# A change to a kernel

A Trainium2 kernel in raw Bass. Each change is traced through the code before it is run; then its result is given, and at the end why.

## The inputs

The reference program's inputs, by name, type and shape:

~~~text
x: float32 [32, 256, 128]
adj: float32 [32, 256, 256]
L0_gnn_w_se: float32 [3, 128]
L0_gnn_b_se: float32 [3]
L0_gnn_conv1_w: float32 [128, 128, 1]
L0_gnn_bn1_g: float32 [128]
L0_gnn_bn1_b: float32 [128]
L0_gnn_bn1_m: float32 [128]
L0_gnn_bn1_v: float32 [128]
L0_gnn_conv2_w: float32 [128, 128, 17]
L0_gnn_bn2_g: float32 [128]
L0_gnn_bn2_b: float32 [128]
L0_gnn_bn2_m: float32 [128]
L0_gnn_bn2_v: float32 [128]
L0_gnn_w_msg: float32 [128, 128]
L0_gnn_b_msg: float32 [128]
L0_gnn_w_ih: float32 [384, 256]
L0_gnn_b_ih: float32 [384]
L0_gnn_w_hh: float32 [384, 128]
L0_gnn_b_hh: float32 [384]
L1_gnn_eps: float32 [1]
L1_gnn_W1: float32 [128, 256]
L1_gnn_b1: float32 [256]
L1_gnn_W2: float32 [256, 128]
L1_gnn_b2: float32 [128]
~~~

## The kernel

This version passes the check below. Parts that the changes do not touch are left out, as marked.

~~~python
import concourse.bass as bass
from concourse import mybir
from contextlib import ExitStack
F32 = mybir.dt.float32
F32R = mybir.dt.float32r
ALU = mybir.AluOpType
ACT = mybir.ActivationFunctionType
BN_EPS = 1e-5
LN_EPS = 1e-5
def build_program(nc, x, adj, w_se, b_se, conv1_w, bn1_g, bn1_b, bn1_m, bn1_v, conv2_w, bn2_g, bn2_b, bn2_m,
                  bn2_v, w_msg, b_msg, w_ih, b_ih, w_hh, b_hh, eps, W1, b1, W2, b2, out):
    B, N, D = x.shape
    HID = W1.shape[1]
    TAPS = conv2_w.shape[2]
    P = 128
    BP = 2
    PAIRS = B // BP
    QUADS = PAIRS // 2
    M = N // 2
    T = BP * N
    TILES = T // P
    PAD = TAPS // 2
    J = N // 4
    JP = J + 5
    HP = 4 * JP
# ... lines 26 to 28 left out
    HALF = 4 * J
    AHEAD = 3
    RING, NAT_RING, T_RING = 4, 3, 5
    SQ = 32
# ... lines 33 to 52 left out
    GATE_R, GATE_Z, GATE_N = range(3)
# ... lines 54 to 57 left out
    BN1, BN2, BIH, BHH, B1 = 0, 4, 8, 11, 14
    VECS = 16
# ... lines 60 to 62 left out
    with ExitStack() as ctx:
        def sb(name, shape, dt=F32):
            return ctx.enter_context(nc.sbuf_tensor(name, shape, dt))
        def sem(name):
            return ctx.enter_context(nc.semaphore(name))
        ps = ctx.enter_context(nc.psum_tensor("ps", [P, 8, 512], F32))
        CV, A1, DA, DB, GR, GNH, GNI, GZ = range(8)
        ident = sb("ident", [P, P])
        conv1_nat = sb("conv1_nat", [P, D])
        late = sb("late", [P, D * TAPS])
# ... lines 73 to 79 left out
        cols = sb("cols", [P, VECS])
# ... lines 81 to 88 left out
        gin2 = sb("gin2", [P, 2, D])
# ... lines 90 to 96 left out
        b_rs = sb("b_rs", [P, 1])
        b_zs = sb("b_zs", [P, 1])
# ... lines 99 to 102 left out
        b2_row = sb("b2_row", [P, D])
        diag = sb("diag", [P, P])
        minus_half = sb("minus_half", [P, 2 * TILES])
        ln_eps = sb("ln_eps", [P, 2 * TILES])
# ... lines 107 to 109 left out
        xT = [sb(f"xT{k}", [P, T]) for k in range(T_RING)]
# ... lines 111 to 114 left out
        last_y2 = g1[:, 0:T].rearrange("c (t f) -> c t f", f=D)
# ... lines 116 to 132 left out
        hidden = sb("hidden", [P, 2, T])
# ... lines 134 to 141 left out
        r_t = sb("r_t", [P, T])
        z_t = sb("z_t", [P, T])
        ghn = sb("ghn", [P, T])
        u = sb("u", [P, T])
        n_t = sb("n_t", [P, T])
        d = sb("d", [P, T])
        yT = sb("yT", [P, T])
        st = sb("st", [P, 2 * TILES, 6])
        mean = sb("mean", [P, 2 * TILES])
        half = sb("half", [P, 2 * TILES])
        sq = sb("sq", [P, 2 * TILES])
        var = sb("var", [P, 2 * TILES])
# ... lines 154 to 159 stand in the diff
        h_hi = sb("h_hi", [P, T], F32R)
        h_lo = sb("h_lo", [P, T], F32R)
        h_plain = v_t[:].rearrange("c v j -> c (v j)")[:, 0:T]
        ident_zero = sem("ident_zero")
        ident_ready = sem("ident_ready")
# ... lines 165 to 200 left out
        out_free = [sem(f"out_free{k}") for k in range(2)]
# ... lines 202 to 210 left out
        r_done = sem("r_done")
        z_done = sem("z_done")
        n_done = sem("n_done")
        y_turned = sem("y_turned")
        agg_done = sem("agg_done")
        hidden0_done = sem("hidden0_done")
        hidden1_done = sem("hidden1_done")
        gin_done = sem("gin_done")
# ... lines 219 to 223 left out
        exp_ready = sem("exp_ready")
# ... lines 225 to 228 left out
        ghn_ready = sem("ghn_ready")
        r_tanh = sem("r_tanh")
        z_tanh = sem("z_tanh")
        n_ready = sem("n_ready")
        x1_ready = sem("x1_ready")
        h_hi_ready = sem("h_hi_ready")
        h_copied = sem("h_copied")
        hidden_ready = sem("hidden_ready")
        out_ready = sem("out_ready")
# ... lines 238 to 252 left out
        u_done = sem("u_done")
        w_ready = sem("w_ready")
        e_ready = sem("e_ready")
        y_ready = sem("y_ready")
        last_d_ready = sem("last_d_ready")
        ln_stats = sem("ln_stats")
        ln_sums = sem("ln_sums")
        ln_terms = sem("ln_terms")
# ... lines 261 to 266 stand in the diff
        lr_built = sem("lr_built")
        d_ready = sem("d_ready")
# ... lines 269 to 274 stand in the diff
        def tile_range(piece):
            return range(2 * piece[0], 2 * (piece[0] + piece[1]))
        def columns_of(piece):
            return slice(N * piece[0], N * (piece[0] + piece[1]))
        def y_bank(n, piece):
            if piece == WHOLE:
                return A1 if n == PAIRS - 1 else GR
            return (GR, CV)[piece[0]]
        def agg_bank(n, piece):
            if piece == WHOLE:
                return GNH if n == PAIRS - 1 else A1
            return (GNI, GZ)[piece[0]]
        def hidden_psum(piece, h):
            if piece == WHOLE:
                return ps[:, DA + h, :]
            return ps[:, ((GNH, GR), (DA, DB))[piece[0]][h], 0:N]
# ... lines 291 to 307 stand in the diff
        assert sum(n for _, _, n in WAVES) == BLOCKS
        def wave_of(block_):
            return 1 + max(n for n, (_, first, _) in enumerate(WAVES) if first <= block_)
        STEPS = 6
        POINT_BANK = {minus(0): CV, plus(0): GNI, minus(1): GNH, plus(1): CV, minus(2): GNI, plus(2): CV, INF: GNH}
        def conv1_bank(k):
            if k < AHEAD:
                return GNI if k == 0 else GR
            return CV if k % 2 == 0 else GNI
        def out_tile(i):
            return out_nat[i % 2]
        block = ctx.enter_context(nc.Block())
        @block.sync
        def _(sp):
            def load_x(k):
                if k >= NAT_RING:
                    sp.wait_ge(x_turned, k - NAT_RING + 1)
                for at in range(P // SQ):
                    dst = x_sq[k % NAT_RING][at * SQ:(at + 1) * SQ].rearrange("n (r c) -> n r c", c=SQ)
                    sp.dma_start(dst, x_squares[k, at]).then_inc(x_loaded[k % NAT_RING], 16)
            def load_adj(i):
                if i >= 2:
                    sp.wait_ge(adj_turned, i - 1)
                for k in range(P // SQ):
                    for b in range(BP):
                        dst = adj_sq[i % 2][k * SQ:(k + 1) * SQ, b].rearrange("n t (r c) -> n t r c", c=SQ)
                        sp.dma_start(dst, adj_squares[i, k, :, b]).then_inc(adj_loaded[i % 2], 16)
            def store(i):
                sp.wait_ge(out_ready, i + 1)
                sp.dma_start(out_pairs[i], out_tile(i)[:].rearrange("p (b t) d -> p b t d", b=BP))\
                    .then_inc(out_free[i % 2], 16)
            load_x(0)
            sp.dma_start(conv1_nat[:], conv1_w.rearrange("o i k -> o (i k)")).then_inc(conv1_loaded, 16)
            for k, vector in enumerate((bn1_v, bn1_g, bn1_b, bn1_m)):
                sp.dma_start(vecs[BN1 + k:BN1 + k + 1, :], vector.unsqueeze(0)).then_inc(vecs_loaded, 16)
            load_x(1)
            sp.dma_start(msg_nat[:], w_msg).then_inc(msg_loaded, 16)
            sp.dma_start(se_nat[:], w_se).then_inc(msg_loaded, 16)
            load_x(2)
            sp.dma_start(hh_nat[:], w_hh.rearrange("(g o) i -> o g i", g=3)).then_inc(hh_loaded, 16)
            load_adj(0)
            sp.dma_start(ih_nat[:], w_ih.rearrange("(g o) i -> o g i", g=3)).then_inc(ih_loaded, 16)
            sp.dma_start(gin1[:], W1).then_inc(gin_loaded, 16)
            sp.dma_start(gin2[:], W2.rearrange("(h p) d -> p h d", h=2)).then_inc(gin_loaded, 16)
# ... lines 352 to 354 left out
            for i in range(PAIRS):
                if i + AHEAD + NAT_RING < PAIRS:
                    load_x(i + AHEAD + NAT_RING)
                if i + 2 < PAIRS:
                    load_adj(i + 2)
# ... lines 360 to 367 stand in the diff
                sp.wait_ge(out_free[k], 16 * (QUADS + k))
        @block.gpsimd
        def _(pool):
            pool.memset(ident[:], 0.0).then_inc(ident_zero, 1)
# ... lines 372 to 377 left out
            pool.memset(ln_eps[:, LN1_SLOTS], 4 * LN_EPS)
# ... lines 379 to 382 left out
            pool.memset(minus_half[:], -0.5).then_inc(consts_ready, 1)
            for dst, vector in ((bse_row, b_se), (bmsg_row, b_msg), (b2_row, b2), (eps_col, eps)):
                pool.dma_start(dst[:], vector.partition_broadcast(P)).then_inc(rows_loaded, 16)
# ... lines 386 to 391 left out
            pool.tensor_tensor(bn_r[:], bn_t[:], minus_half[:, 0:2], ALU.pow).then_inc(bn_rsqrt, 1)
            pool.wait_ge(bn_ready, 1)
            pool.tensor_tensor(ls[:].rearrange("c p a -> c (p a)"), bn_scale[:, 1:2].to_broadcast([P, 6]),
                               lambdas[:].rearrange("c p a -> c (p a)"), ALU.mult).then_inc(ls_ready, 1)
            def build_lr(k):
                hi, lo = lr[:, :, 0:3], lr[:, :, 6:9]
                if k >= 1:
                    pool.wait_ge(lr_turned, k)
                pool.wait_ge(s_ready, k + 1)
                pool.tensor_tensor(s_sq[:], s_nat[:], s_nat[:], ALU.mult)
                pool.tensor_tensor(lr[:, :, 12:15], s_nat[:], s_nat[:], ALU.mult)
                pool.tensor_copy(hi, s_nat[:]).then_inc(s_hi_ready, 1)
                pool.wait_ge(s_hi_ready, k + 1)
                pool.tensor_tensor(lo, s_nat[:], hi.bitcast(F32), ALU.subtract)
                pool.tensor_tensor(lr[:, :, 15:18], s_sq[:], lr[:, :, 12:15].bitcast(F32),
                                   ALU.subtract).then_inc(s_lo_ready, 1)
                pool.tensor_copy(lr[:, :, 3:6], hi.bitcast(F32))
                for at in (0, 6):
                    pool.tensor_scalar(lr[:, :, S_PAD + at:S_PAD + at + 3], hi.bitcast(F32), -2.0, 0.0,
                                       ALU.mult, ALU.add)
                pool.wait_ge(s_lo_ready, k + 1)
                pool.tensor_tensor(lr[:, :, S_PAD + 18:S_PAD + 24], lr[:, :, 12:18].bitcast(F32),
                                   zeros[:], ALU.add)
                pool.tensor_copy(lr[:, :, 9:12], lo.bitcast(F32))
                for at in (3, 9):
                    ins = pool.tensor_scalar(lr[:, :, S_PAD + at:S_PAD + at + 3], lo.bitcast(F32), -2.0, 0.0,
                                             ALU.mult, ALU.add)
                ins.then_inc(lr_built, 1)
            def scale_shift(n, slots):
                pool.wait_ge(ln_terms, n)
                pool.tensor_tensor(neg_mean[:, slots], mean[:, slots], minus_half[:, slots], ALU.mult)
                pool.wait_ge(ln_var, n)
                pool.tensor_tensor(rstd[:, slots], var[:, slots], minus_half[:, slots], ALU.pow).then_inc(ln_rstd, 1)
# ... lines 425 to 435 stand in the diff
            pool.wait_ge(gin_loaded, 16 * 2)
# ... lines 437 to 460 stand in the diff
            for k, vector in enumerate((bn2_v, bn2_g, bn2_b, bn2_m)):
                act.dma_start(vecs[BN2 + k:BN2 + k + 1, :], vector.unsqueeze(0)).then_inc(vecs_loaded, 16)
            for at, vector in ((BIH, b_ih), (BHH, b_hh), (B1, b1)):
                n = vector.shape[0] // P
                act.dma_start(vecs[at:at + n, :], vector.rearrange("(k c) -> k c", k=n)).then_inc(vecs_loaded, 16)
            def copy_x(k):
                act.wait_ge(x_turned, k + 1)
                act.activation(x_hi[k % RING][:], xT[k % T_RING][:], ACT.Copy).then_inc(x_hi_ready, 1)
            def first_conv_out(k):
# ... lines 470 to 473 left out
                src = ps[:, conv1_bank(k), :].rearrange("c (b n) -> c b n", b=BP)
                dst = hs[:, at * HP:(at + BP) * HP].rearrange("c (b n) -> c b n", b=BP)[:, :, PAD:PAD + N]
                act.activation(dst, src, ACT.Relu, bias=bn_shift[:, 0:1], scale=bn_scale[:, 0:1])\
                    .then_inc(h1_ready, 1)
            def shift_x(k):
# ... lines 479 to 481 left out
                act.activation(yc[(k // 2) % 2][:, k % 2, :], xT[k % T_RING][:], ACT.Identity,
                               bias=bn_shift[:, 1:2]).then_inc(xs_ready, 1)
            def relu_msg(k):
# ... lines 485 to 487 left out
                act.activation(msg[k % 2][:], msg_pre[:], ACT.Relu).then_inc(msg_ready, 1)
# ... lines 489 to 514 left out
            def conv_first(i):
                act.wait_ge(conv_added, i // 2 + 1)
                if i >= 1:
                    act.wait_ge(z_done, i)
                act.activation(xc_hi[:], yc[(i // 2) % 2][:, i % 2, :], ACT.Relu).then_inc(xc_hi_ready, 1)
            def xn_first(i):
                act.wait_ge(xn_done, i + 1)
                act.activation(xn_hi[:], ps[:, GNI, :], ACT.Copy).then_inc(xn_hi_ready, 1)
            def gate_hidden(i):
                act.wait_ge(xgate_done, i + 1)
                act.activation(ghn[:], ps[:, GNH, :], ACT.Identity, bias=cols[:, BHH + GATE_N:BHH + GATE_N + 1])\
                    .then_inc(ghn_ready, 1)
            def reset_gate(i):
                act.wait_ge(r_done, i + 1)
                act.activation(r_t[:], ps[:, GR, :], ACT.Tanh, bias=b_rs[:], scale=0.5).then_inc(r_tanh, 1)
            def update_gate(i):
# ... lines 531 to 544 stand in the diff
            def agg_first(n):
                act.wait_ge(agg_done, n)
                act.activation(h_hi[:], ps[:, A1, :], ACT.Copy).then_inc(h_hi_ready, 1)
            def agg_copy(n, piece=WHOLE):
# ... lines 549 to 560 stand in the diff
                if i >= 2:
                    act.wait_ge(out_free[i % 2], 16 * (i // 2))
                for t in range(TILES):
                    ins = act.activation(out_tile(i)[:, t, :], y2[:, t, :], ACT.Identity,
                                         bias=shift[:, TILES + t:TILES + t + 1],
                                         scale=rstd[:, TILES + t:TILES + t + 1])
                ins.then_inc(out_ready, 1)
            def copy_wave(n):
                bank, first, blocks = WAVES[n]
# ... lines 570 to 573 left out
            act.activation(conv1_hi[:], ps[:, GZ, 0:P], ACT.Copy).then_inc(conv1_hi_ready, 1)
            copy_x(0)
            act.wait_ge(vecs_turned, 1)
            act.activation(cols[:], ps[:, CV, 0:VECS], ACT.Copy).then_inc(cols_ready, 1)
# ... lines 578 to 584 left out
            act.activation(msgse[:, 0:P + 3], ps[:, GZ, 0:P + 3], ACT.Copy).then_inc(msgse_ready, 1)
# ... lines 586 to 603 left out
            for i in range(PAIRS - 1):
                q, even = i // 2, i % 2 == 0
                ahead = q + 1 if not even and q + 1 < QUADS else None
# ... lines 607 to 657 left out
                reset_gate(i)
                if ahead is not None:
                    v_first(ahead, 2)
                update_gate(i)
                if message(i) is not None:
                    relu_msg(message(i))
            last = PAIRS - 1
            conv_first(last)
            exponential(last)
# ... lines 667 to 691 stand in the diff
                dve.wait_ge(x_loaded[k % NAT_RING], 16 * (P // SQ) * (k // NAT_RING + 1))
                dve.transpose(xT[k % T_RING][:], x_sq[k % NAT_RING][:]).then_inc(x_turned, 1)
            def split_x(k):
                dve.wait_ge(x_hi_ready, k + 1)
                dve.tensor_tensor(x_lo[k % RING][:], xT[k % T_RING][:], x_hi[k % RING][:].bitcast(F32),
                                  ALU.subtract).then_inc(x_ready, 1)
            def split_wave(n):
                bank, first, blocks = WAVES[n]
                dve.wait_ge(w_hi_ready, n + 1)
                dve.tensor_tensor(w_lo[:, first:first + blocks, :], ps[:, bank, 0:blocks * P],
                                  w_hi[:, first:first + blocks, :].bitcast(F32), ALU.subtract).then_inc(w_split, 1)
            def padded(tile, at, n=2):
                return tile[:, at:at + 4 * VN].rearrange("c (j s) -> c j s", s=4)[:, :, 0:n]
            def v_pair(q, a, step):
# ... lines 706 to 710 left out
                dve.scalar_tensor_tensor(v_t[:, minus(a), :], ev[:, :, 0], -ALPHAS[a], ev[:, :, 1],
                                         ALU.mult, ALU.add).then_inc(v_ready, 1)
            def v_unit_first(q):
# ... lines 714 to 717 left out
                dve.tensor_tensor(ev[:], ev[:], padded(hs, 0), ALU.add).then_inc(v_step, 1)
            def v_differences(q):
                dve.tensor_tensor(g1[:], hs[:, 2:2 + GLEN], hs[:, 0:GLEN], ALU.subtract).then_inc(v_step, 1)
# ... lines 721 to 788 left out
            def turn_adj(i):
                dve.wait_ge(adj_loaded[i % 2], 16 * (P // SQ) * BP * (i // 2 + 1))
                if i < 2:
                    dve.wait_ge(u_ready, 3)
                else:
                    dve.wait_ge(agg_done, i - 1)
                dve.transpose(adjT[i % 2][:].rearrange("c b n -> c (b n)"),
                              adj_sq[i % 2][:].rearrange("c b t n -> c (b t n)")).then_inc(adj_turned, 1)
            def mask(i):
                dve.wait_ge(adj_turned, i + 1)
                dve.wait_ge(exp_ready, i + 1)
                if i >= 1:
                    dve.wait_ge(xn_done, i)
                dve.tensor_tensor(amask[:], adjT[i % 2][:], expd[:], ALU.mult).then_inc(amask_ready, 1)
# ... lines 803 to 813 left out
            def new_gate(i):
                dve.wait_ge(r_tanh, i + 1)
                dve.wait_ge(ghn_ready, i + 1)
                dve.scalar_tensor_tensor(u[:], r_t[:], 1.0, ghn[:], ALU.add, ALU.mult).then_inc(u_done, 1)
                dve.wait_ge(n_done, i + 1)
                dve.wait_ge(u_done, i + 1)
                dve.scalar_tensor_tensor(u[:], u[:], 0.5, ps[:, GNI, :], ALU.mult, ALU.add).then_inc(w_ready, 1)
            def state_out(i):
                dve.wait_ge(z_tanh, i + 1)
                dve.wait_ge(d_ready, i + 1)
                dve.scalar_tensor_tensor(d[:], z_t[:], 1.0, d[:], ALU.add, ALU.mult).then_inc(e_ready, 1)
# ... lines 825 to 834 stand in the diff
                dve.wait_ge(y2_ready, n)
# ... lines 836 to 843 stand in the diff
                dve.tensor_tensor(var[:, slots], st[:, slots, 2], st[:, slots, 5], ALU.add).then_inc(ln_sums, 1)
# ... lines 845 to 851 stand in the diff
                    .then_inc(ln_var, 1)
            def agg_second(n):
                dve.wait_ge(h_hi_ready, n)
                dve.tensor_tensor(h_lo[:], ps[:, A1, :], h_hi[:].bitcast(F32), ALU.subtract).then_inc(h_ready, 1)
            def ln2_residual(n, piece=WHOLE):
                ts = tiles_of(piece)
                dve.wait_ge(gin_done, n)
                dve.wait_ge(x1b_ready, n)
                src = ps[:, out_bank(piece), :].rearrange("c (t f) -> c t f", t=TILES)[:, ts]
                dve.tensor_tensor((y2 if piece == WHOLE else last_y2)[:, ts], src, x1b[:, ts], ALU.add)\
                    .then_inc(y2_ready, 1)
# ... lines 863 to 871 left out
            dve.tensor_tensor(parts_unit[1], taps[:, :, :, 3], taps[:, :, :, 1], ALU.add).then_inc(tap_terms, 1)
# ... lines 873 to 876 left out
            dve.tensor_tensor(u_unit[0], parts_unit[0], parts_unit[1], ALU.subtract).then_inc(u_ready, 1)
# ... lines 878 to 924 left out
            for i in range(PAIRS - 1):
                q, even = i // 2, i % 2 == 0
                ahead = q + 1 if not even and q + 1 < QUADS else None
# ... lines 928 to 971 left out
                else:
# ... lines 973 to 977 left out
                    if ahead is not None:
                        conv_sum(ahead, 0)
                    conv_second(i)
                    if ahead is not None:
                        v_other(ahead, 2)
                new_gate(i)
                if message(i) is not None:
                    message_out(message(i))
                if ahead is not None:
                    v_second(ahead, 2)
                if i >= 1:
# ... lines 989 to 1035 stand in the diff
                pe.matmul(dst, w_hi[:, block_, :], moving_hi, start=start, stop=False)
                pe.matmul(dst, w_hi[:, block_, :], moving_lo, start=False, stop=False)
                return pe.matmul(dst, w_lo[:, block_, :], moving_hi, start=False, stop=stop)
            def gate_product(bank, source, g, moving_hi, moving_lo, start, stop):
                return split_product(ps[:, bank, :], GATE[source] + g, moving_hi[:], moving_lo[:], start, stop)
            def point(q, v):
# ... lines 1042 to 1044 left out
                dst = ps[:, POINT_BANK[v], 0:HALF].rearrange("c (b j) -> c b j", b=4)
# ... lines 1046 to 1049 left out
            def point_minus(q, a):
# ... lines 1051 to 1056 left out
                elif a == 1:
                    if i >= 0:
                        pe.wait_ge(ghn_ready, i + 1)
                    else:
                        pe.wait_ge(rows_ready, 1)
                elif a == 2 and i >= 1:
                    pe.wait_ge(w_ready, i)
                point(q, minus(a)).then_inc(minus_done, 1)
            def point_plus(q, a):
                i = 2 * q + (-1 if a == 0 else 0)
                if q == 0:
                    pe.wait_ge(w_split, wave_of(point_block(plus(a), 3)))
                if a == 0 and i < 0:
                    pe.wait_ge(h1_ready, 1)
                elif a == 0 and i >= 1:
                    pe.wait_ge(w_ready, i)
                elif a == 1:
                    pe.wait_ge(minus_copied, 3 * q + 1)
                    if q >= 1 and 2 * q + 2 < PAIRS:
                        pe.wait_ge(h1_ready, 2 * q + 3)
                elif a == 2:
                    pe.wait_ge(pm_ready, 3 * q + 2)
                point(q, plus(a)).then_inc(plus_done, 1)
# ... lines 1080 to 1085 left out
            def turn_wave(n):
                bank, first, blocks = WAVES[n]
# ... lines 1088 to 1119 left out
            def first_conv(k):
# ... lines 1121 to 1127 left out
                dst, hi, lo = ps[:, conv1_bank(k), :], x_hi[k % RING][:], x_lo[k % RING][:]
# ... lines 1129 to 1182 left out
            def x_reset_gate(i):
                if i >= 1:
                    pe.wait_ge(x1_ready, i)
                    pe.wait_ge(r_tanh, i)
# ... lines 1187 to 1191 left out
            def conv_gates(i):
                pe.wait_ge(xc_ready, i + 1)
                for g, bank, done in ((GATE_R, GR, r_done), (GATE_N, GNI, n_done), (GATE_Z, GZ, z_done)):
                    gate_product(bank, FROM_CONV, g, xc_hi, xc_lo, False, True).then_inc(done, 1)
# ... lines 1196 to 1201 left out
            def neighbours(i):
                pe.wait_ge(msg_ready, i + 1)
                pe.wait_ge(amask_ready, i + 1)
                if i % 2 == 0 and head(i) is not None:
# ... lines 1206 to 1208 left out
                batch_products(WHOLE, GNI, msg[i % 2], amask).then_inc(xn_done, 1)
            def turn_y(n, piece=WHOLE):
                bank = y_bank(n, piece)
                pe.wait_ge(y_ready, n)
                for t in tile_range(piece):
# ... lines 1214 to 1220 stand in the diff
            def gin_hidden(n, i):
                pe.wait_ge(gin_split, 1)
                pe.wait_ge(h_ready, n)
                pe.wait_ge(exp_ready, i + 1)
                for h, done in ((0, hidden0_done), (1, hidden1_done)):
                    dst, out_cols = hidden_psum(WHOLE, h), slice(h * P, (h + 1) * P)
                    pe.matmul(dst, gin1_hi[:, out_cols], h_hi[:], start=True, stop=False)
                    pe.matmul(dst, gin1_hi[:, out_cols], h_lo[:], start=False, stop=False)
                    pe.matmul(dst, gin1_lo[:, out_cols], h_hi[:], start=False, stop=True).then_inc(done, 1)
            def plain_hidden(n, h, piece=WHOLE):
# ... lines 1231 to 1246 stand in the diff
            pe.wait_ge(conv1_loaded, 16)
            pe.transpose(ps[:, GZ, 0:P], conv1_nat[:], ident[:]).then_inc(conv1_turned, 1)
            pe.wait_ge(vecs_loaded, 16 * 11)
            pe.transpose(ps[:, CV, 0:VECS], vecs[:], ident[0:VECS, 0:VECS]).then_inc(vecs_turned, 1)
# ... lines 1251 to 1258 left out
            pe.transpose(ps[:, GZ, P:P + 3], se_nat[:], ident[0:3, 0:3]).then_inc(msgse_turned, 1)
# ... lines 1260 to 1276 left out
            for i in range(PAIRS - 1):
                q, even = i // 2, i % 2 == 0
                ahead = q + 1 if not even and q + 1 < QUADS else None
                if i >= 1:
                    turn_lr(i)
                if even:
# ... lines 1283 to 1288 stand in the diff
                    pe.wait_ge(h1_ready, 3)
                    turn_wave(6)
                distances(i)
                if i == 0:
                    pe.wait_ge(hh_loaded, 16)
                    pe.wait_ge(w_split, 6)
# ... lines 1295 to 1301 stand in the diff
                    first_conv(head(i))
                if i == 0:
                    turn_wave(8)
                    pe.wait_ge(ih_loaded, 16)
                    pe.wait_ge(w_split, wave_of(DOUBLE))
                    turn_wave(9)
                if even:
                    point_plus(q, 2)
# ... lines 1310 to 1312 left out
                if i == 0:
                    pe.wait_ge(exp_ready, 1)
# ... lines 1315 to 1334 left out
            last = PAIRS - 1
            hi, lo = x_hi[last % RING], x_lo[last % RING]
            distances(last)
            x_gates(last)
            pe.wait_ge(r_tanh, last)
            gate_product(GR, FROM_X, GATE_R, hi, lo, True, False)
            pe.wait_ge(y2_ready, last - 1)
            turn_y(last)
            pe.wait_ge(xc_ready, PAIRS)
            pe.wait_ge(w_ready, last)
            for g, bank in ((GATE_R, GR), (GATE_N, GNI), (GATE_Z, GZ)):
                gate_product(bank, FROM_CONV, g, xc_hi, xc_lo, g == GATE_N, False)
            pe.wait_ge(msg_ready, PAIRS)
# ... lines 1348 to 1365 stand in the diff
                for h in range(2):
                    plain_hidden(PAIRS + k, h, HALVES[k])
            for k in range(BP):
                gin_out(PAIRS + k, HALVES[k])
# ... lines 1370 to 1389 left out
~~~

## The check

Each version is built for the chip and then run in the instruction-level simulator with its race detector on. The run must end, and the outputs must be finite and agree with the reference within bounds. A version can fail by a data race, a semaphore race, a deadlock, NaN or inf, wrong values, a read of memory that it has not written, or a refusal by the build. The simulator fills memory that was never written with NaN and refuses most reads of bytes that still belong to an earlier tile. The race detector takes semaphore waits and drains, with what follows from them, as order. Queue order serves between TensorE's matmuls and transposes, except in the row-tile case below; on another engine it does not order a compute instruction's write after an earlier compute instruction's read, whatever the distance. It also counts as data races, when nothing orders them, two engines on one PSUM bank and 32-partition quadrant, reads included; two matmuls from different row tiles of one tiling mode into one bank and quadrant; and two Pool instructions in which different Q7 cores both read or both write the same 16 partitions, the cores being counted from each operand's start partition. A wait on an engine's compute instruction covers its earlier compute instructions. Most reads of SBUF or PSUM bytes last written under another tensor's name are refused, padding included.

## Change 1, to the kernel above

~~~diff
--- before.py
+++ after.py
@@ -154,6 +154,7 @@
         rstd = sb("rstd", [P, 2 * TILES])
         shift = sb("shift", [P, 2 * TILES])
         neg_mean = sb("neg_mean", [P, 2 * TILES])
+        moments = sb("moments", [P, TILES, 2])
         x1 = sb("x1", [P, TILES, D])
         mix_x1 = x1[:].rearrange("c t f -> c (t f)")
         mix = (yT[:, 0:2 * P], u[:, 0:2 * P], mix_x1[:, 0:2 * P], mix_x1[:, 2 * P:4 * P])
@@ -261,6 +262,11 @@
         ln_var = sem("ln_var")
         h_ready = sem("h_ready")
         y2_ready = sem("y2_ready")
+        tail_stats = sem("tail_stats")
+        tail_moments = sem("tail_moments")
+        tail_var = sem("tail_var")
+        tail_x1_ready = sem("tail_x1_ready")
+        tail_hidden_ready = sem("tail_hidden_ready")
         last_out_ready = sem("last_out_ready")
         s_hi_ready = sem("s_hi_ready")
         s_lo_ready = sem("s_lo_ready")
@@ -269,6 +275,7 @@
         ln_rstd = sem("ln_rstd")
         ln_shift = sem("ln_shift")
         x1b_ready = sem("x1b_ready")
+        tail_rstd = sem("tail_rstd")
         WHOLE, HALVES = (0, BP), ((0, 1), (1, 1))
         def tiles_of(piece):
             return slice(2 * piece[0], 2 * (piece[0] + piece[1]))
@@ -291,17 +298,16 @@
         def out_bank(piece):
             return A1 if piece == WHOLE else (GNI, GZ)[piece[0]]
         LN1_SLOTS, LN2_SLOTS, BOTH_SLOTS = slice(0, TILES), slice(TILES, 2 * TILES), slice(0, 2 * TILES)
-        def half_slots(piece):
-            return slice(2 * piece[0], 2 * (piece[0] + piece[1]))
         def head(i):
             return i + AHEAD if i + AHEAD < PAIRS else None
         def message(i):
             return i + 2 if i + 2 < PAIRS else None
         def ln_slots(i):
             return BOTH_SLOTS if i >= 2 else LN1_SLOTS
-        TAIL_LN1 = [PAIRS + k for k in range(BP)]
-        TAIL_LN2_WHOLE = PAIRS + BP
-        TAIL_LN2 = [PAIRS + BP + 1 + k for k in range(BP)]
+        TAIL_LN1_WHOLE = 1
+        TAIL_LN1 = [2 + k for k in range(BP)]
+        TAIL_LN2 = [2 + BP + k for k in range(BP)]
+        TAIL_JOINT_LN2 = PAIRS
         WAVES = [(DA, UNIT, 4), (CV, W16, 1), (DB, UNIT + 4, 4), (A1, DOUBLE, 4), (GZ, DOUBLE + 4, 4),
                  (GZ, HALVED, 4), (GR, HALVED + 4, 4), (GZ, GATE[FROM_X], 3), (GR, INF_TAPS, 4),
                  (A1, GATE[FROM_NMP], 3), (DA, GATE[FROM_CONV], 3)]
@@ -360,8 +366,8 @@
                 if i >= 2:
                     store(i - 2)
             store(PAIRS - 2)
-            for k, ready in enumerate((out_ready, last_out_ready)):
-                sp.wait_ge(ready, (PAIRS, 1)[k])
+            for k in range(BP):
+                sp.wait_ge(last_out_ready, k + 1)
                 sp.dma_start(out_pairs[PAIRS - 1][:, k], out_tile(PAIRS - 1)[:, 2 * k:2 * k + 2, :])\
                     .then_inc(out_free[(PAIRS - 1) % 2], 16)
             for k in range(2):
@@ -425,11 +431,9 @@
                 pool.wait_ge(ln_rstd, n)
                 pool.tensor_tensor(shift[:, slots], neg_mean[:, slots], rstd[:, slots], ALU.mult)\
                     .then_inc(ln_shift, 1)
-            def add_b2(n, piece=WHOLE):
-                ts = tiles_of(piece)
+            def add_b2(n):
                 pool.wait_ge(x1_ready, n)
-                pool.tensor_tensor(x1b[:, ts], x1[:, ts],
-                                   b2_row[:].unsqueeze(1).to_broadcast([P, 2 * piece[1], D]), ALU.add)\
+                pool.tensor_tensor(x1b, x1[:], b2_row[:].unsqueeze(1).to_broadcast([P, TILES, D]), ALU.add)\
                     .then_inc(x1b_ready, 1)
             pool.wait_ge(rows_loaded, 16 * 4)
             build_lr(0)
@@ -437,24 +441,36 @@
             pool.tensor_copy(gin1_hi[:], gin1[:]).then_inc(gin_hi_ready, 1)
             pool.wait_ge(gin_hi_ready, 1)
             pool.tensor_tensor(gin1_lo[:], gin1[:], gin1_hi[:].bitcast(F32), ALU.subtract).then_inc(gin_split, 1)
-            for i in range(PAIRS):
+            for i in range(PAIRS - 1):
                 if i >= 1:
                     scale_shift(i, ln_slots(i))
-                if i + 1 < PAIRS:
-                    build_lr(i + 1)
+                build_lr(i + 1)
                 if i >= 1:
                     add_b2(i)
-                if i + 1 < PAIRS:
-                    pool.wait_ge(n_ready, i + 1)
-                    pool.tensor_tensor(d[:], xT[i % T_RING][:], n_t[:], ALU.subtract).then_inc(d_ready, 1)
-            for k in range(BP):
-                scale_shift(TAIL_LN1[k], tiles_of(HALVES[k]))
+                pool.wait_ge(n_ready, i + 1)
+                pool.tensor_tensor(d[:], xT[i % T_RING][:], n_t[:], ALU.subtract).then_inc(d_ready, 1)
+            def tail_scale(n, piece):
+                ts = tiles_of(piece)
+                pool.wait_ge(tail_var, n)
+                pool.tensor_tensor(rstd[:, ts], moments[:, ts, 1], minus_half[:, ts], ALU.pow).then_inc(tail_rstd, 1)
+            def tail_b2(n, piece):
+                ts = tiles_of(piece)
+                pool.wait_ge(tail_x1_ready, n)
+                pool.tensor_tensor(x1b[:, ts], x1[:, ts],
+                                   b2_row[:].unsqueeze(1).to_broadcast([P, 2 * piece[1], D]), ALU.add)\
+                    .then_inc(x1b_ready, 1)
+            tail_scale(TAIL_LN1_WHOLE, WHOLE)
+            pool.wait_ge(y2_ready, PAIRS - 2)
+            tail_b2(TAIL_LN1_WHOLE, WHOLE)
+            scale_shift(PAIRS - 1, LN2_SLOTS)
+            for k in range(BP):
+                tail_scale(TAIL_LN1[k], HALVES[k])
             pool.wait_ge(y2_ready, PAIRS - 1)
             for k in range(BP):
-                add_b2(PAIRS + k, HALVES[k])
-            scale_shift(TAIL_LN2_WHOLE, LN2_SLOTS)
-            for k in range(BP):
-                scale_shift(TAIL_LN2[k], half_slots(HALVES[k]))
+                tail_b2(TAIL_LN1[k], HALVES[k])
+            scale_shift(TAIL_JOINT_LN2, LN2_SLOTS)
+            for k in range(BP):
+                tail_scale(TAIL_LN2[k], HALVES[k])
         @block.scalar
         def _(act):
             act.dma_start(conv2_nat, conv2_w).then_inc(conv2_loaded, 16)
@@ -531,14 +547,24 @@
                 act.wait_ge(z_done, i + 1)
                 act.activation(z_t[:], ps[:, GZ, :], ACT.Tanh, bias=b_zs[:], scale=-0.5).then_inc(z_tanh, 1)
                 act.wait_ge(w_ready, i + 1)
-                for piece in (WHOLE,) if i + 1 < PAIRS else HALVES:
-                    cs = columns_of(piece)
-                    act.activation(n_t[:, cs], u[:, cs], ACT.Tanh, bias=cols[:, BIH + GATE_N:BIH + GATE_N + 1])\
-                        .then_inc(n_ready, 1)
-            def ln1_apply(n, ln, piece=WHOLE):
-                bank = y_bank(n, piece)
+                act.activation(n_t[:], u[:], ACT.Tanh, bias=cols[:, BIH + GATE_N:BIH + GATE_N + 1]).then_inc(n_ready, 1)
+            def last_reset(k):
+                cs = columns_of(HALVES[k])
+                act.wait_ge(r_done, PAIRS)
+                act.activation(r_t[:, cs], ps[:, GR, cs], ACT.Tanh, bias=b_rs[:], scale=0.5).then_inc(r_tanh, 1)
+            def last_update(k):
+                cs = columns_of(HALVES[k])
+                act.wait_ge(z_done, PAIRS)
+                act.activation(z_t[:, cs], ps[:, GZ, cs], ACT.Tanh, bias=b_zs[:], scale=-0.5).then_inc(z_tanh, 1)
+            def last_new(k):
+                cs = columns_of(HALVES[k])
+                act.wait_ge(w_ready, PAIRS + k)
+                act.activation(n_t[:, cs], u[:, cs], ACT.Tanh, bias=cols[:, BIH + GATE_N:BIH + GATE_N + 1])\
+                    .then_inc(n_ready, 1)
+            def ln1_apply(n, ln):
+                bank = y_bank(n, WHOLE)
                 act.wait_ge(ln_shift, ln)
-                for t in tile_range(piece):
+                for t in range(TILES):
                     ins = act.activation(x1[:, t, :], ps[:, bank, t * P:(t + 1) * P], ACT.Identity,
                                          bias=shift[:, t:t + 1], scale=rstd[:, t:t + 1])
                 ins.then_inc(x1_ready, 1)
@@ -549,12 +575,11 @@
                 cs = columns_of(piece)
                 act.wait_ge(agg_done, n)
                 act.activation(h_plain[:, cs], ps[:, agg_bank(n, piece), cs], ACT.Copy).then_inc(h_copied, 1)
-            def gin_relu(n, piece=WHOLE):
-                cs = columns_of(piece)
+            def gin_relu(n):
                 act.wait_ge(hidden0_done, n)
-                act.activation(hidden[:, 0, cs], hidden_psum(piece, 0), ACT.Relu, bias=cols[:, B1:B1 + 1])
+                act.activation(hidden[:, 0, :], hidden_psum(WHOLE, 0), ACT.Relu, bias=cols[:, B1:B1 + 1])
                 act.wait_ge(hidden1_done, n)
-                act.activation(hidden[:, 1, cs], hidden_psum(piece, 1), ACT.Relu, bias=cols[:, B1 + 1:B1 + 2])\
+                act.activation(hidden[:, 1, :], hidden_psum(WHOLE, 1), ACT.Relu, bias=cols[:, B1 + 1:B1 + 2])\
                     .then_inc(hidden_ready, 1)
             def ln2_apply(i, ln):
                 act.wait_ge(ln_shift, ln)
@@ -667,25 +692,22 @@
             gate_hidden(last)
             act.wait_ge(xn_done, PAIRS)
             act.activation(xn_hi[:], ps[:, CV, :], ACT.Copy).then_inc(xn_hi_ready, 1)
-            ln1_apply(last, last)
-            reset_gate(last)
-            update_gate(last)
             agg_copy(last)
+            for k in range(BP):
+                last_reset(k)
+            for k in range(BP):
+                last_new(k)
+                last_update(k)
+            gin_relu(last)
             ln2_apply(last - 2, last)
-            gin_relu(last)
-            for k in range(BP):
-                ln1_apply(PAIRS + k, TAIL_LN1[k], HALVES[k])
             for k in range(BP):
                 agg_copy(PAIRS + k, HALVES[k])
             for k in range(BP):
-                gin_relu(PAIRS + k, HALVES[k])
-            ln2_apply(PAIRS - 2, TAIL_LN2_WHOLE)
-            act.wait_ge(ln_shift, TAIL_LN2[0])
-            act.wait_ge(out_free[(PAIRS - 1) % 2], 16 * ((PAIRS - 1) // 2))
-            for t in tile_range(HALVES[0]):
-                ins = act.activation(out_tile(PAIRS - 1)[:, t, :], last_y2[:, t, :], ACT.Identity,
-                                     bias=shift[:, t:t + 1], scale=rstd[:, t:t + 1])
-            ins.then_inc(out_ready, 1)
+                cs = columns_of(HALVES[k])
+                act.wait_ge(hidden0_done, PAIRS + k)
+                act.activation(hidden[:, 0, cs], hidden_psum(HALVES[k], 0), ACT.Relu, bias=cols[:, B1:B1 + 1])\
+                    .then_inc(hidden_ready, 1)
+            ln2_apply(PAIRS - 2, TAIL_JOINT_LN2)
         @block.vector
         def _(dve):
             def turn_x(k):
@@ -825,10 +847,10 @@
                 dve.wait_ge(e_ready, i + 1)
                 dve.scalar_tensor_tensor(yT[:], xT[i % T_RING][:], 4.0, d[:], ALU.mult, ALU.subtract)\
                     .then_inc(y_ready, 1)
-            def ln1_tiles(n, piece=WHOLE):
-                bank = y_bank(n, piece)
+            def ln1_tiles(n):
+                bank = y_bank(n, WHOLE)
                 dve.wait_ge(y_turned, n)
-                for t in tile_range(piece):
+                for t in range(TILES):
                     ins = dve.bn_stats(st[:, t, :], ps[:, bank, t * P:(t + 1) * P])
                 return ins
             def ln2_tiles(n):
@@ -836,8 +858,7 @@
                 for t in range(TILES):
                     ins = dve.bn_stats(st[:, TILES + t, :], y2[:, t, :])
                 return ins
-            def join_halves(n, slots, ins, eps_slots=None):
-                eps_slots = eps_slots or slots
+            def join_halves(n, slots, ins):
                 ins.then_inc(ln_stats, 1)
                 dve.wait_ge(ln_stats, n)
                 dve.tensor_tensor(half[:, slots], st[:, slots, 1], st[:, slots, 4], ALU.subtract)
@@ -845,7 +866,7 @@
                 dve.tensor_tensor(mean[:, slots], st[:, slots, 1], st[:, slots, 4], ALU.add)
                 dve.wait_ge(ln_sums, n)
                 dve.tensor_tensor(sq[:, slots], half[:, slots], half[:, slots], ALU.mult)
-                dve.scalar_tensor_tensor(var[:, slots], var[:, slots], 1.0 / D, ln_eps[:, eps_slots],
+                dve.scalar_tensor_tensor(var[:, slots], var[:, slots], 1.0 / D, ln_eps[:, slots],
                                          ALU.mult, ALU.add).then_inc(ln_terms, 1)
                 dve.wait_ge(ln_terms, n)
                 dve.scalar_tensor_tensor(var[:, slots], sq[:, slots], 0.25, var[:, slots], ALU.mult, ALU.add)\
@@ -989,47 +1010,81 @@
                     ln2_residual(i)
             last = PAIRS - 1
             conv_second(last)
+            turn_adj(last)
             state_out(last - 1)
-            ln2_tiles(last - 1)
-            ins = ln1_tiles(last)
-            turn_adj(last)
+            def tail_variance(n, piece, tile, eps):
+                ts = tiles_of(piece)
+                for t in tile_range(piece):
+                    ins = dve.bn_stats(st[:, t, :], tile(t))
+                ins.then_inc(tail_stats, 1)
+                dve.wait_ge(tail_stats, n)
+                for t in tile_range(piece):
+                    ins = dve.bn_aggr(moments[:, t, :], st[:, t, :])
+                ins.then_inc(tail_moments, 1)
+                dve.wait_ge(tail_moments, n)
+                dve.tensor_scalar(moments[:, ts, 1], moments[:, ts, 1], eps, None, ALU.add).then_inc(tail_var, 1)
+            def tail_apply(n, piece, dst, src):
+                dve.wait_ge(tail_rstd, n)
+                for t in tile_range(piece):
+                    ins = dve.tensor_scalar(dst[:, t, :], src(t), moments[:, t, 0:1], rstd[:, t:t + 1],
+                                            ALU.subtract, ALU.mult)
+                return ins
+            def y_tiles(n, piece):
+                return lambda t: ps[:, y_bank(n, piece), t * P:(t + 1) * P]
+            dve.wait_ge(y_turned, last)
+            tail_variance(TAIL_LN1_WHOLE, WHOLE, y_tiles(last, WHOLE), 4 * LN_EPS)
             mask(last)
-            join_halves(last, BOTH_SLOTS, ins)
             adj_diagonal(last)
+            dve.wait_ge(agg_done, last - 1)
+            dve.wait_ge(x1b_ready, last - 1)
+            tail_apply(TAIL_LN1_WHOLE, WHOLE, x1, y_tiles(last, WHOLE)).then_inc(tail_x1_ready, 1)
             dve.wait_ge(xn_hi_ready, PAIRS)
             dve.tensor_tensor(xn_lo[:], ps[:, CV, :], xn_hi[:].bitcast(F32), ALU.subtract).then_inc(xn_ready, 1)
-            new_gate(last)
-            for k in range(BP):
-                cs = columns_of(HALVES[k])
-                dve.wait_ge(n_ready, PAIRS + k)
-                dve.wait_ge(z_tanh, PAIRS)
-                last_x = xT[(PAIRS - 1) % T_RING]
+            ins = ln2_tiles(last - 1)
+            join_halves(last, LN2_SLOTS, ins)
+            last_x = xT[last % T_RING]
+            for k in range(BP):
+                n, cs = PAIRS + k, columns_of(HALVES[k])
+                dve.wait_ge(r_tanh, n)
+                dve.wait_ge(ghn_ready, PAIRS)
+                dve.scalar_tensor_tensor(u[:, cs], r_t[:, cs], 1.0, ghn[:, cs], ALU.add, ALU.mult).then_inc(u_done, 1)
+                dve.wait_ge(n_done, PAIRS)
+                dve.wait_ge(u_done, n)
+                dve.scalar_tensor_tensor(u[:, cs], u[:, cs], 0.5, ps[:, GNI, cs], ALU.mult, ALU.add)\
+                    .then_inc(w_ready, 1)
+            for k in range(BP):
+                n, cs = PAIRS + k, columns_of(HALVES[k])
+                dve.wait_ge(n_ready, n)
                 dve.tensor_tensor(d[:, cs], last_x[:, cs], n_t[:, cs], ALU.subtract).then_inc(last_d_ready, 1)
                 dve.wait_ge(last_d_ready, 1 + k)
-                dve.scalar_tensor_tensor(d[:, cs], z_t[:, cs], 1.0, d[:, cs], ALU.add, ALU.mult)\
-                    .then_inc(e_ready, 1)
-                dve.wait_ge(e_ready, PAIRS + k)
+                dve.wait_ge(z_tanh, n)
+                dve.scalar_tensor_tensor(d[:, cs], z_t[:, cs], 1.0, d[:, cs], ALU.add, ALU.mult).then_inc(e_ready, 1)
+                dve.wait_ge(e_ready, n)
                 dve.scalar_tensor_tensor(yT[:, cs], last_x[:, cs], 4.0, d[:, cs], ALU.mult, ALU.subtract)\
                     .then_inc(y_ready, 1)
             for k in range(BP):
-                ins = ln1_tiles(PAIRS + k, HALVES[k])
-                join_halves(TAIL_LN1[k], tiles_of(HALVES[k]), ins)
+                dve.wait_ge(y_turned, PAIRS + k)
+                tail_variance(TAIL_LN1[k], HALVES[k], y_tiles(PAIRS + k, HALVES[k]), 4 * LN_EPS)
+            dve.wait_ge(agg_done, last)
+            dve.wait_ge(x1b_ready, last)
+            for k in range(BP):
+                tail_apply(TAIL_LN1[k], HALVES[k], x1, y_tiles(PAIRS + k, HALVES[k])).then_inc(tail_x1_ready, 1)
             ln2_residual(last)
             ins = ln2_tiles(last)
-            join_halves(TAIL_LN2_WHOLE, LN2_SLOTS, ins)
+            join_halves(TAIL_JOINT_LN2, LN2_SLOTS, ins)
+            for k in range(BP):
+                cs = columns_of(HALVES[k])
+                dve.wait_ge(hidden1_done, PAIRS + k)
+                dve.tensor_scalar(hidden[:, 1, cs], hidden_psum(HALVES[k], 1), cols[:, B1 + 1:B1 + 2], 0.0,
+                                  ALU.add, ALU.max).then_inc(tail_hidden_ready, 1)
             for k in range(BP):
                 ln2_residual(PAIRS + k, HALVES[k])
                 dve.wait_ge(y2_ready, PAIRS + k)
-                for t in tile_range(HALVES[k]):
-                    ins = dve.bn_stats(st[:, t, :], last_y2[:, t, :])
-                join_halves(TAIL_LN2[k], half_slots(HALVES[k]), ins,
-                            slice(TILES, TILES + 2))
-            dve.wait_ge(ln_shift, TAIL_LN2[1])
+                tail_variance(TAIL_LN2[k], HALVES[k], lambda t: last_y2[:, t, :], LN_EPS)
             dve.wait_ge(out_free[(PAIRS - 1) % 2], 16 * ((PAIRS - 1) // 2))
-            for t in tile_range(HALVES[1]):
-                ins = dve.tensor_scalar(out_tile(PAIRS - 1)[:, t, :], last_y2[:, t, :], rstd[:, t:t + 1],
-                                        shift[:, t:t + 1], ALU.mult, ALU.add)
-            ins.then_inc(last_out_ready, 1)
+            for k in range(BP):
+                tail_apply(TAIL_LN2[k], HALVES[k], out_tile(PAIRS - 1), lambda t: last_y2[:, t, :])\
+                    .then_inc(last_out_ready, 1)
         @block.tensor
         def _(pe):
             def split_product(dst, block_, moving_hi, moving_lo, start, stop):
@@ -1214,7 +1269,10 @@
                     ins = pe.transpose(ps[:, bank, t * P:(t + 1) * P], yT[:, t * P:(t + 1) * P], ident[:])
                 ins.then_inc(y_turned, 1)
             def aggregate(n, i, piece=WHOLE):
-                pe.wait_ge(x1_ready, n)
+                if n < PAIRS - 1:
+                    pe.wait_ge(x1_ready, n)
+                else:
+                    pe.wait_ge(tail_x1_ready, n - PAIRS + 2)
                 pe.wait_ge(adj_diag_ready, i + 1)
                 bank = agg_bank(n, piece)
                 batch_products(piece, bank, x1, adjT[i % 2]).then_inc(agg_done, 1)
@@ -1231,16 +1289,19 @@
                 pe.wait_ge(h_copied, n - PAIRS + 2)
                 pe.matmul(hidden_psum(piece, h), gin1[:, h * P:(h + 1) * P], h_plain[:, columns_of(piece)],
                           start=True, stop=True).then_inc((hidden0_done, hidden1_done)[h], 1)
+            def out_tiles(bank, tiles):
+                for t in tiles:
+                    for h in range(2):
+                        ins = pe.matmul(ps[:, bank, t * P:(t + 1) * P], hidden[:, h, t * P:(t + 1) * P],
+                                        gin2[:, h, :], start=(h == 0), stop=(h == 1))
+                return ins
             def gin_out(n, piece=WHOLE):
-                bank = out_bank(piece)
                 pe.wait_ge(hidden_ready, n)
                 if n < PAIRS - 1:
                     pe.wait_ge(h_ready, n)
-                for t in tile_range(piece):
-                    for h in range(2):
-                        ins = pe.matmul(ps[:, bank, t * P:(t + 1) * P], hidden[:, h, t * P:(t + 1) * P],
-                                        gin2[:, h, :], start=(h == 0), stop=(h == 1))
-                ins.then_inc(gin_done, 1)
+                if piece != WHOLE:
+                    pe.wait_ge(tail_hidden_ready, n - PAIRS + 1)
+                out_tiles(out_bank(piece), tile_range(piece)).then_inc(gin_done, 1)
             pe.wait_ge(ident_ready, 1)
             for _ in range(28):
                 pe.transpose(ps[:, GNI, 0:P], ident[:], ident[:])
@@ -1283,6 +1344,8 @@
                     point_plus(q, 1)
                 elif ahead is not None:
                     point_minus(ahead, 0)
+                if i == 1:
+                    point_plus(ahead, 0)
                 if i >= 1:
                     turn_y(i)
                 if i == 0:
@@ -1295,7 +1358,7 @@
                     turn_wave(7)
                 if even:
                     point_minus(q, 2)
-                elif ahead is not None:
+                elif ahead is not None and i > 1:
                     point_plus(ahead, 0)
                 x_gates(i)
                 if head(i) is not None:
@@ -1348,18 +1411,19 @@
             pe.wait_ge(amask_ready, PAIRS)
             pe.wait_ge(pm_ready, 3 * QUADS)
             batch_products(WHOLE, CV, msg[last % 2], amask).then_inc(xn_done, 1)
+            pe.wait_ge(ghn_ready, PAIRS)
+            aggregate(last, last - 1)
             pe.wait_ge(xn_ready, PAIRS)
             for g, bank, done in ((GATE_R, GR, r_done), (GATE_N, GNI, n_done), (GATE_Z, GZ, z_done)):
                 gate_product(bank, FROM_NMP, g, xn_hi, xn_lo, False, True).then_inc(done, 1)
-            pe.wait_ge(ghn_ready, PAIRS)
-            aggregate(last, last - 1)
+            pe.wait_ge(exp_ready, PAIRS)
+            for h in range(2):
+                plain_hidden(last, h)
             turn_y(PAIRS, HALVES[0])
-            pe.wait_ge(exp_ready, PAIRS)
-            plain_hidden(last, 0)
+            pe.wait_ge(hidden_ready, last)
+            out_tiles(out_bank(WHOLE), tile_range(HALVES[0]))
             turn_y(PAIRS + 1, HALVES[1])
-            plain_hidden(last, 1)
-            pe.wait_ge(x1_ready, last)
-            gin_out(last)
+            out_tiles(out_bank(WHOLE), tile_range(HALVES[1])).then_inc(gin_done, 1)
             for k in range(BP):
                 aggregate(PAIRS + k, last, HALVES[k])
             for k in range(BP):
~~~

### Trace

Step 1. Hunks in order.
- New tensor `moments` [P, TILES, 2]: 4 × 2 × 4 = 32 bytes per partition, as T = 512 and TILES = 4. Six new semaphores.
- `half_slots` goes. TAIL indices change: LN1_WHOLE 1, LN1 2 and 3, LN2 4 and 5, JOINT_LN2 = PAIRS.
- Sync: the last two stores both wait `last_out_ready`.
- Pool: loop shortened; `tail_scale` and `tail_b2` added; tail reordered.
- Scalar: `last_reset`, `last_update`, `last_new` by halves; `ln1_apply` and `gin_relu` whole only; tail reordered.
- Vector: layer norm 1 of the tail moves here (`tail_variance`, `tail_apply`), with half of the relu and the last output.
- Tensor: `aggregate` waits `tail_x1_ready` in the tail; `out_tiles` is split out; plus(0) moves earlier at i = 1; tail reordered.

Step 2. Store counts. `out_ready` now rises once per `ln2_apply`, for pairs 0 to PAIRS-2. `store(PAIRS - 2)` waits PAIRS-1, the last such count. `last_out_ready` rises twice, in Vector's final loop, and sync waits 1, then 2. The counts agree.

Step 3. Half-counted gates. With L = PAIRS-1 earlier increments, `r_tanh`, `z_tanh`, `n_ready`, `u_done`, `w_ready`, `e_ready` and `y_ready` each reach PAIRS and PAIRS+1. Vector waits `r_tanh` PAIRS+k; Scalar waits `w_ready` PAIRS+k; `turn_y(PAIRS + k)` waits `y_ready` PAIRS+k. Scalar issues both resets before `last_new(0)`, so nothing circular appears.

Step 4. Pool counts. `x1b_ready` gets PAIRS-2 from the loop, PAIRS-1 from `tail_b2(1)`, then PAIRS and PAIRS+1. `ln_shift` gets PAIRS-2, then `scale_shift(PAIRS - 1)`, then PAIRS. Vector's `join_halves(last, ...)` and `join_halves(TAIL_JOINT_LN2, ...)` match. `tail_rstd` runs 1, 2, 3, 4, 5, matching `tail_var`.

Step 5. Does the tail deadlock? PE's `aggregate(last, last - 1)` wants `tail_x1_ready` 1. Vector gives it after `tail_variance`, `mask(last)`, `adj_diagonal(last)` and `agg_done` last-1, none of which needs this aggregate. Vector's `xn_hi_ready` comes from Scalar, before `agg_copy(last)`. Pool's `tail_b2(1)` needs that same apply and `y2_ready` PAIRS-2, which Vector raises before it. No cycle is seen in the printed lines.

Step 6. Are banks reused safely? `turn_y(PAIRS, half 0)` writes GR. Its `y_ready` PAIRS follows both Vector gate halves, which waited `r_tanh` PAIRS+1, so both Scalar reads of GR are over. `out_tiles` writes A1, which held y(last); PE earlier waited `tail_x1_ready` 1, after Vector's last read. `aggregate(PAIRS, half 0)` writes GNI after Vector's `w_ready` reads. Hidden half 0 in GNH and GR follows `h_copied` 2 and `tail_x1_ready` 2. These are ordered.

Step 7. `x1` and `moments`. The half `tail_apply` overwrites `x1` after `agg_done` last and `x1b_ready` last, covering both readers. `moments` is rewritten after a wait on a later Vector increment (`tail_stats`), covering earlier Vector reads. Pool rewrites `rstd` LN1 slots after `tail_var`, set after those reads. Nothing is open here.

Step 8. Legality. `tensor_scalar` takes two fp32 [P, 1] scalars, which the Trainium skill allows when they share a dtype. Pool touches only SBUF. The factor 4 in `4 * LN_EPS` fits the doubled y (4x minus e). The bare `x1b` operand is declared in left-out lines; `x1b[:, ts]` elsewhere is consistent with either a tensor or a view, so nothing is concluded.

Step 9. Moved `point_plus(ahead, 0)` at i = 1: it still waits `w_ready` 1 and still precedes `x_gates(1)`. Its bank is GNI. Some of the other users of GNI there are in left-out lines, so only that is recorded.

Step 10. Scalar's reordering around `y2`. Before: `ln2_apply(last - 2, last)` then `gin_relu(last)`. After: `gin_relu(last)` then `ln2_apply(last - 2, last)`. The apply reads `y2[:, t, :]` for four tiles. `y2` is not indexed by parity anywhere: `ln2_residual` writes `(y2 if piece == WHOLE else last_y2)[:, ts]`, so `ln2_residual(last)` rewrites the very same bytes with pair PAIRS-2. What holds that write back until Scalar has read pair PAIRS-3?

Before the change: `gin_done` last required `hidden_ready` last, which came from `gin_relu(last)`, behind the apply on Scalar. A wait on a later Scalar compute instruction covers earlier compute ones, so the read was ordered.

Now `hidden_ready` last is incremented before the apply. The wait covers nothing after it.

Step 11. Search for another path from Scalar's apply to Vector's `ln2_residual(last)`.
- `gin_done` last: PE passed `h_copied` 1 (`agg_copy(last)`, before), `hidden_ready` last (before), `y_ready` PAIRS and PAIRS+1 (Vector).
- `x1b_ready` last: Pool's `tail_b2(1)`, from `tail_x1_ready` 1 and `y2_ready` PAIRS-2; no Scalar apply.
- `tail_rstd` 2 and 3: Pool after `scale_shift(PAIRS - 1)`. That orders after `ln_shift` last, which lets the apply start, not finish.
- `agg_done` last, `n_ready`, `z_tanh`, `r_tanh`: all Scalar points before the apply.
- The apply's own increment `out_ready` goes only to sync, whose `out_free` Vector awaits at the end, after the write.
- Scalar's next increments, `h_copied` 2 and 3, are awaited by PE only after it issues `gin_done` last.

No path exists. Scalar's read and Vector's write of `y2` are unordered.

Step 12. The same apply reads `shift` and `rstd` at the LN2 slots. Pool rewrites them in `scale_shift(TAIL_JOINT_LN2, LN2_SLOTS)`, after `ln_terms` and `ln_var` PAIRS from Vector, which follow `ln2_residual(last)`. The missing edge leaves these unordered too: a second pair of the same fault.

Step 13. Weighing. Counts, banks and operands close elsewhere in the printed lines, and no wait is circular. The overwrite of `y2` lacks any semaphore after the swap of `gin_relu(last)` and `ln2_apply(last - 2, last)`, and a race detector works on order rather than luck of timing. The LN2 scale slots follow it. The forecast is a data race on `y2` between Scalar's apply and Vector's residual, ahead of any wrong value.

Verdict before the run: it fails with a data race (chance of passing: 6 in 100).

### Result

The version failed with a data race.

~~~text
RaceCondition: Single-core race (core 0)
WRITE(late) without proper synchronization with prior op READ(late) which is Activation instruction #443, but this WRITE is only synchronized with Activation instructions through #442.
Prior Instruction I-1708 : ACT Activation wait:S[out_free1]>=96 out=[dt.float32@late_set+1536:[[2176, 128], [1, 128]]] in=[dt.float32@late_set+512:[[2176, 128], [1, 128]], dt.float32@shift_set+4:[[8, 128], [1, 1]], dt.float32@rstd_set+4:[[8, 128], [1, 1]], 0] func=ActivationFunctionType.Identity 
Current Instruction I-3203 : DVE TensorTensor wait:S[x1b_ready]>=15 out=[dt.float32@late_set+512:[[2176, 128], [1, 512]]] in=[dt.float32@ps_set+512:[[4096, 128], [1, 512]], dt.float32@late_set:[[2176, 128], [1, 512]]] op=AluOpType.add  update:S[y2_ready]++1
~~~

## Trying a fix

Steps 10 and 11 found it: Activation #443 is the first tile of `ln2_apply(last - 2, last)`, and I-3203, with `x1b_ready`>=15, is `ln2_residual(last)`. Vector must wait for `out_ready` PAIRS - 2, which keeps the new Scalar order and cures step 12 as well.

~~~diff
--- before.py
+++ after.py
@@ -1070,4 +1070,5 @@
             for k in range(BP):
                 tail_apply(TAIL_LN1[k], HALVES[k], x1, y_tiles(PAIRS + k, HALVES[k])).then_inc(tail_x1_ready, 1)
+            dve.wait_ge(out_ready, PAIRS - 2)
             ln2_residual(last)
             ins = ln2_tiles(last)
~~~

The applies for pairs 0 to PAIRS - 3 raise `out_ready` to PAIRS - 2, so the wait covers every `y2` read. The next increment needs `ln_shift` PAIRS, which follows Vector's wait. The apply needs `ln_shift` last, an earlier store and `gin_relu(last)`, none of which needs this residual, so no cycle arises. The remaining risk is a second race in the reordered tail or around the moved `point_plus`. Chance of passing: 86 in 100.

The patched version passed the check.

The run confirms that waiting for `out_ready` PAIRS - 2 ends the reported race and brings no deadlock; the patched version was not run on a chip. It cures the fault and keeps every line of change 1. It gives up only the freedom of `ln2_residual(last)` to run before the apply is done. Moving `ln2_apply(last - 2, last)` back before `gin_relu(last)` would also order them, but takes back that reordering. No hunk was tested alone, the moved `point_plus` included.

## Why change 1 failed

The deciding rule is in the check's text: a wait on an engine's compute instruction covers that instruction and its earlier compute instructions, never later ones. In the passing kernel the apply stood before `gin_relu(last)`, so Vector's wait for `gin_done`, which reaches Scalar through `hidden_ready`, covered its reads.

The Trainium skill's architecture page says that engines run in parallel, ordered only by semaphores, and that unsynchronised access is a real hazard. A chip could therefore give wrong outputs for pair 13; not run.

The trace in hindsight. The trace's forecast was right. Steps 10 and 11 decided it, and both hold. The second fault, in step 12, is the rewrite of `shift` and `rstd` in the LN2 slots. The patched version does not have it, because the new wait precedes the Vector work that feeds `ln_terms` and `ln_var` 16. Steps 8 and 9 left doubts to left-out lines: `x1b` is likely a view at offset 0 of `late`, and the pass of the patched version settles the GNI order for the checker only.

To carry over. When one engine's instructions are reordered, list each wait that covered a moved read or write through a later increment on that engine, and check that the next conflicting access from another engine is still ordered after it.
